# Sigmoid attention layer followed by a routed top-two expert feed-forward

A Trainium2 kernel in raw Bass, and a series of changes to it. Each change is traced through the code, then its result is given.

The kernel runs sigmoid attention for four batches, routes each token to two experts, and combines the two expert results with gates, layer norms and residuals. With the shapes of the check there are `NT` = 32 token columns, `FT` = 39 expert tiles per half, and `PARTS` = 8 final parts of `FP` = 4 columns. In the final phase the sync queue loads a part's two results into `two[q % 4]`, the scalar engine scales them by `gates`, gpsimd adds them into `fo[q % 2]`, and the vector engine takes statistics and builds `fz[q % 4]`. Parts 0 to 3 run beside the last expert tiles through `final_beside`, and parts 4 to 7 run in `final_after`, where `both_std` handles one part's first norm and the previous part's second norm together. Engines are ordered by counted semaphores such as `z_loaded`, `weighted`, `mixed`, `f_added`, `f_var` and `f_root`.

## The inputs

The reference program's inputs, by name, type and shape:

~~~text
L0_attn_x: float32 [4, 1024, 128]
L0_attn_Wq: float32 [128, 128]
L0_attn_bq: float32 [128]
L0_attn_Wk: float32 [128, 128]
L0_attn_bk: float32 [128]
L0_attn_Wv: float32 [128, 128]
L0_attn_bv: float32 [128]
L0_attn_Wo: float32 [128, 128]
L0_attn_bo: float32 [128]
L0_attn_layerscale: float32 [128]
L0_ffn_gate_w: float32 [8, 128]
L0_ffn_expert_bias: float32 [8]
L0_ffn_w_up: float32 [8, 512, 128]
L0_ffn_w_down: float32 [8, 128, 512]
~~~

## The kernel

This version passes the check below. Parts that the changes do not touch are left out, as marked.

~~~python
from contextlib import ExitStack
import numpy as np
import concourse.bass as bass
from concourse import mybir
F32 = mybir.dt.float32
F32R = mybir.dt.float32r
I32 = mybir.dt.int32
U32 = mybir.dt.uint32
ALU = mybir.AluOpType
ACT = mybir.ActivationFunctionType
AX = mybir.AxisListType
P = 128
LN_EPS = 1e-5
GATE_EPS = 1e-6
class Count:
    def __init__(self, sem):
        self.sem, self.n = sem, 0
    def up(self, ins):
        self.n += 1
        ins.then_inc(self.sem, 1)
    def settle(self, eng, ins):
        self.up(ins)
        eng.wait_ge(self.sem, self.n)
def build_program(nc, x, Wq, bq, Wk, bk, Wv, bv, Wo, bo, layerscale, gate_w, expert_bias, w_up, w_down, out):
    B, S, D = x.shape
    E, I, _ = w_up.shape
    assert D == P and S % 512 == 0 and I == 512
    BT = S // P
    NT = B * BT
    HALVES = 2
    HT = NT // HALVES
    HB = B // HALVES
    TOPK = 2
    FT = (HT * P * TOPK + E * (P - 1)) // P
    TILES = HALVES * FT
    STEPS = TILES + 3
    UNROLL = 4
    PEEL = 21
    LOOP = (FT - 6 - PEEL) // UNROLL - 1
    AFTER = PEEL + UNROLL * LOOP
    BESIDE = FT + 8
    LATE = AFTER - 3
    ROUTED_AT = 16
    ROWS_AT = 1
    PACK = UNROLL + 3
    IC = I // P
    QG = S // 512
    GT = 512 // P
    LOG_S = float(np.log(np.float32(S)))
    K_SCALE = float(1.0 / np.sqrt(np.float32(D)))
    REC = D + 2
    xs = [nc.dram_tensor(f"sorted_x{h}", [FT * P, REC], F32, kind="Internal").ap() for h in range(HALVES)]
    zs_dram = [nc.dram_tensor(f"results{h}", [TOPK * (HT + FT) * P, D], F32, kind="Internal").ap() for h in range(HALVES)]
    x_t = x.rearrange("b (t p) d -> p (b t) d", p=P)
    out_t = out.rearrange("b (t p) d -> p (b t) d", p=P)
    with ExitStack() as ctx:
        def sb(name, shape, dt=F32):
            return ctx.enter_context(nc.sbuf_tensor(name, shape, dt))
        def sem(name):
            return ctx.enter_context(nc.semaphore(name))
        X = sb("X", [P, NT, D])
# ... lines 62 to 89 left out
        QK = sb("QK", [P, BT, 2, P])
        V = sb("V", [P, 2, BT, D])
# ... lines 92 to 96 left out
        L = sb("L", [P, NT, E])
# ... lines 98 to 102 left out
        r_f = sb("r_f", [P, 2, 2, BT])
        eps = sb("eps", [P, 1])
        std_f = sb("std_f", [P, BT])
        r_qkp = sb("r_qkp", [P, 3, BT])
        nv, ntm = (sb(n, [P, 3 * BT]) for n in ("newton_v", "newton_t"))
# ... lines 108 to 113 left out
        kk = sb("kk", [P, HT])
        oh = [sb(f"oh{k}", [P, HT, E]) for k in range(TOPK)]
        ra = sb("ra", [P, HT, E])
        rb = sb("rb", [P, HT, E])
        ED = sb("ED", [P, HT, E + 1])
# ... lines 119 to 123 left out
        ntile = sb("ntile", [P, E])
        endt = sb("endt", [P, E])
        base = sb("base", [P, E])
        ext = sb("ext", [P, FT, E])
        exf = sb("exf", [P, FT])
        exp_packed = sb("exp_packed", [P, FT])
        experts = sb("experts", [P, HALVES, FT], I32)
        gates = sb("gates", [P, HALVES, TOPK, HT])
        slots_f = sb("slots_f", [P, HT])
        slots = sb("slots", [P, HALVES, TOPK, HT], U32)
        tile_first = sb("tile_first", [P, HALVES, FT])
        goes_to = sb("goes_to", [P, FT, 2])
        rows_f = sb("rows_f", [P, FT])
        rows = sb("rows", [P, HALVES, FT], U32)
        xin = sb("xin", [P, 4, D])
        xT_hi = sb("xT_hi", [P, 2, P], F32R)
        xT_lo = sb("xT_lo", [P, 2, P], F32R)
        hid = probs[:, 0, :].rearrange("p (a i) -> p a i", a=2)
        hT_hi = kT_hi[:, 0, :].rearrange("p (a i) -> p a i", a=2)
        hT_lo = kT_lo[:, 0, :].rearrange("p (a i) -> p a i", a=2)
        yo = sb("yo", [P, 4, D])
        yo_late = QK[:, :, :, :].rearrange("p t a d -> p (t a) d")
        FP = BT // 2
        PARTS = NT // FP
        v_flat = V[:, :, :, :].rearrange("p a t d -> p (a t d)").rearrange("p (t k d) -> p t k d", k=TOPK, d=D)
        two = [buf[:, a * FP:(a + 1) * FP, :, :] for buf in (QK, v_flat) for a in range(2)]
        fo = [proj[:, a * FP:(a + 1) * FP, :] for a in range(2)]
        oT_flat = oT[:, :].rearrange("p (t d) -> p t d", d=D)
        xn2T_flat = xn2T[:, :].rearrange("p (t d) -> p t d", d=D)
        fz = [buf[:, a * FP:(a + 1) * FP, :] for buf in (oT_flat, xn2T_flat) for a in range(2)]
        psS = ctx.enter_context(nc.psum_tensor("psS", [P, 2, S], F32))
        psO = ctx.enter_context(nc.psum_tensor("psO", [P, S], F32))
        psW = ctx.enter_context(nc.psum_tensor("psW", [P, 2, 512], F32))
        psU = psS[:, 0, :].rearrange("p (a n) -> p a n", a=2)
        psH = psS[:, 1, :].rearrange("p (a n) -> p a n", a=2)
        psX = psO[:, 0:P]
        psY = psO[:, 512:512 + 2 * D]
        x_loaded = [sem(f"x_loaded{b}") for b in range(B)]
        w_loaded = sem("w_loaded")
        row_loaded = sem("row_loaded")
        gate_loaded = sem("gate_loaded")
        scale_loaded = sem("scale_loaded")
        squares = sem("squares")
        up_loaded = [sem(f"up_loaded{i}") for i in range(2)]
        dn_loaded = [sem(f"dn_loaded{i}") for i in range(2)]
        cleared = sem("cleared")
        consts = sem("consts")
        weights_ready = sem("weights_ready")
        step_done = sem("step_done")
# ... lines 173 to 202 left out
        late_scattered = sem("late_scattered")
        z_loaded = [sem(f"z_loaded{q}") for q in range(PARTS)]
        weighted = sem("weighted")
        mixed = sem("mixed")
        f_var = sem("f_var")
        f_root = sem("f_root")
# ... lines 209 to 211 left out
        final_ready = sem("final_ready")
        stored = [sem(f"stored{q}") for q in range(PARTS)]
        s_dve, s_pool = sem("dve_own"), sem("pool_own")
        def front(b):
            return {1: [("qkv", b, t) for t in range(3, 6)], 2: [("qkv", b, t) for t in range(6, BT)],
                    3: [("kT", b, 0), ("kT", b, 1)], 4: [("qT", b, 0), ("qT", b, 1)]}
        def back(b):
            later = int(b == B - 2)
            early = int(b == HB - 1)
            return {1 + later: [("pj", b, 0)], 2 + later: [("pj", b, 1)], 7 - early: [("nT", b, 0), ("nT", b, 1), ("lg", b, 0)]}
        def weights_of(J):
            b, j = divmod(J, BT)
            n = {0: 0, 1: 1, 5: 2, 6: 3}.get(j)
            return [] if n is None else [("wu" if n % 2 == 0 else "wd", 2 * b + n // 2, 0)]
        def own_work(b):
            later = int(b == B - 1)
            return {2 + later: [("std_qkp", b + 1)], 3 + later: [("scale_q", b + 1), ("residual", b - 1)], 4 + later: [("stats_n", b - 1)],
                    6 + later - int(b == HB): [("norm_n", b - 1)]}
        CHOOSE = ("choose_first", "choose_second", "choose_both")
        SLOTS = ("expert_bases", "tokens_places", "token_slots", "tile_experts", "pack_experts", "gates")
# ... lines 232 to 237 left out
        NJ = B * BT
        for J in range(NJ):
            b, j = divmod(J, BT)
            plan.append(("scores", J, None))
            if b > 0 and not (b == B - 1 and j == BT - 1):
                plan += [("step", J, st) for st in back(b - 1).get(j, [])]
            if b + 1 < B:
                plan += [("step", J, st) for st in front(b + 1).get(j, [])]
            plan += [("step", J, st) for st in weights_of(J)]
            plan += [("own", w, None) for w in own_work(b).get(j, [])]
            if j == BT - 1 and b + 2 < B:
                plan += [("step", J, ("xT", b + 2, g)) for g in range(QG)] + [("own", ("stats_x", b + 2), None)]
            if j == BT - 2 and b == HB:
                plan += [("own", (w, 0), None) for w in CHOOSE]
            if j == BT - 1 and b == HB:
                plan += [("step", J, ("rt", 0, 0))] + [("own", (w, 0), None) for w in SLOTS[:3]]
            if j == 0 and b == HB + 1:
                plan += [("own", (w, 0), None) for w in SLOTS[3:]]
            if J > 0:
                plan.append(("pv", J - 1, None))
            if j == 0 and b + 1 < B:
                plan += [("step", J, ("qkv", b + 1, t)) for t in range(3)]
        plan.append(("pv", NJ - 1, None))
        plan += [("step", NJ, s) for s in back(B - 2)[BT - 1]]
        plan += [("step", NJ, s) for s in (("pj", B - 1, 0), ("pj", B - 1, 1))]
        LAST = tuple(f"last_{n}" for n in range(10))
# ... lines 264 to 272 left out
        final_beside = {}
        for q in range(PARTS // 2):
            for n, kinds in {-3: ["mix a"], -2: ["mix b"], 0: ["stat"], 1: ["std a"], 2: ["std b"], 3: ["add"], 4: ["stat2"], 5: ["std2 a"],
                             6: ["std2 b"], 7: ["norm2 a"], 8: ["norm2 b"]}.items():
                final_beside.setdefault(BESIDE + 8 * q + n, []).extend([(kind, q) for kind in kinds])
        final_after = [("mix a", PARTS // 2), ("mix b", PARTS // 2)]
        for c in range(PARTS // 2, PARTS + 1):
            final_after += [(kind, q) for kind, q in (("mix a", c + 1), ("mix b", c + 1), ("add", c - 1)) if PARTS // 2 <= q < PARTS]
            final_after.append(("both_std", c))
            if PARTS // 2 <= c - 1 < PARTS:
                final_after += [("norm2 a", c - 1), ("norm2 b", c - 1)]
        READERS = {"wa": "A", "gt": "V", "wv": "A", "wb": "A", "wc": "A", "xT": "A", "qkv": "V", "qT": "AV", "kT": "AV", "pj": "V",
# ... lines 285 to 292 left out
        def bank(s):
            return psW[:, number[s] % 2, :]
        def wdn_parts(e):
            return wdn[:, 2 * e * I:2 * (e + 1) * I].rearrange("p (c a h) -> p c a h", a=2, h=D)
        def late(t):
            return LATE <= t < FT
        def outputs(t):
            return yo_late[:, t - LATE, :] if late(t) else yo[:, t % 4, :]
        def ring_uses(t):
            return len([u for u in range(t % 4, t, 4) if not late(u)])
        def columns_of_round(c):
            return (0 if c < PARTS else FP), (2 * FP if c > PARTS // 2 else FP)
        def r_first(q):
            return r_f[:, q % 2, :, 0:FP]
        def r_second(q):
            return r_f[:, (q + 1) % 2, :, FP:2 * FP]
        block = ctx.enter_context(nc.Block())
        @block.sync
        def _(sp):
            def load_column(i, r):
                return sp.dma_start(b_col[:, i:i + 1], r.rearrange("(d a) -> d a", a=1))
# ... lines 314 to 331 left out
            def load_results(q):
                h = q * FP // HT
                if q * FP % HT == 0:
                    sp.wait_ge(late_scattered, 16 * (FT - LATE))
                    for t in (range(LATE - 4, LATE) if h == 0 else range(TILES - 4, TILES)):
                        sp.wait_ge(y_scattered[t % 4], 16 * (ring_uses(t) + 1))
                if q >= 4:
                    sp.wait_ge(mixed, q - 3)
                t = q * FP % HT
                src = zs_dram[h][TOPK * t * P:TOPK * (t + FP) * P, :].rearrange("(t p k) d -> p t k d", p=P, k=TOPK)
                sp.dma_start(two[q % 4], src).then_inc(z_loaded[q], 16)
            def store_final(q):
                sp.wait_ge(final_ready, q + 1)
                sp.dma_start(out_t[:, q * FP:(q + 1) * FP, :], fz[q % 4]).then_inc(stored[q], 16)
            def load(t, k=0):
                h, i = divmod(t, FT)
                if i == 0:
                    sp.wait_ge(scattered[h], 16 * HT * TOPK)
                if t >= UNROLL:
                    sp.wait_ge(xT_done, UNROLL * k + t - UNROLL + 1)
                sp.dma_start(xin[:, t % 4, :], xs[h][bass.ds(UNROLL * P * k + i * P, P), 0:D]).then_inc(xin_loaded[t % 4], 16)
                if i == 3 and t < PEEL or i == 3 and h > 0:
                    if h > 0:
                        sp.wait_ge(rows_found, h)
                    sp.dma_start(goes_to[:, :, :], xs[h].rearrange("(r p) d -> p r d", p=P)[:, :, D:D + 2]).then_inc(goes_loaded, 16)
# ... lines 357 to 361 left out
            for t in range(AFTER, STEPS):
                if t + 6 < TILES:
                    load(t + 6)
                if t == FT + 3:
                    for q in range(PARTS // 2):
                        load_results(q)
                for kind, q in final_beside.get(t - 1, []):
                    if kind == "norm2 b":
                        store_final(q)
            for q in range(PARTS // 2, PARTS):
                load_results(q)
            for q in range(PARTS // 2, PARTS):
                store_final(q)
            for q in range(PARTS):
                sp.wait_ge(stored[q], 16)
        @block.gpsimd
        def _(pool):
# ... lines 379 to 383 left out
            own.settle(pool, pool.memset(no_token[:, :, :], 0.0))
            pool.iota(no_token[:, 0, D:D + 1], pattern=[[0, 1]], base=TOPK * HT * P, channel_multiplier=TOPK,
                      allow_small_or_imprecise_dtypes=True).then_inc(consts, 1)
            own.settle(pool, pool.memset(ones[:, :], 1.0))
            pool.affine_select(out=before[:, :], in_=ones[:, :], compare_op=ALU.is_gt, fill=0.0, base=0,
                               pattern=[[1, P]], channel_multiplier=-1).then_inc(consts, 1)
            pool.memset(eps[:, :], LN_EPS)
            pool.memset(neg_log_s[:, :], -LOG_S).then_inc(consts, 1)
            for e in range(E):
# ... lines 393 to 396 left out
            pool.memset(seg[:, :].rearrange("p (e t) -> p e t", t=HT)[:, :, 0:1], 0.0).then_inc(consts, 1)
            own.settle(pool, pool.iota(slots_f[:, :], pattern=[[TOPK * P, HT]], base=0, channel_multiplier=TOPK,
                                       allow_small_or_imprecise_dtypes=True))
            for h in range(HALVES):
# ... lines 401 to 403 left out
            def scatter(h, t):
                for c in range(TOPK):
                    pool.indirect_dma_start(xs[h][:, :], bass.IndirectOffsetOnAxis(ap=slots[:, h, c, t:t + 1], axis=0),
                                            rec[:, h * HT + t, :], None).then_inc(scattered[h], 16)
            def scatter_y(h, i):
                t = h * FT + i
                pool.wait_ge(yo_ready, t + 1)
                pool.indirect_dma_start(zs_dram[h][:, :], bass.IndirectOffsetOnAxis(ap=rows[:, h, i:i + 1], axis=0),
                                        outputs(t), None).then_inc(late_scattered if late(t) else y_scattered[t % 4], 16)
            pool.wait_ge(cleared, 16 * HALVES)
            pool.wait_ge(xn2_ready, QG * HB)
            pool.wait_ge(routed, 1)
            for t in range(HT):
                scatter(0, t)
            pool.wait_ge(rows_found, 1)
            turn = ROUTED_AT - 3
            done = 0
            for i in range(LATE):
                if i == turn:
                    pool.wait_ge(xn2_ready, QG * B)
                    pool.wait_ge(routed, HALVES)
                if i >= turn:
                    for t in range(done, min(HT, 2 + (i - turn))):
                        scatter(1, t)
                        done = t + 1
                scatter_y(0, i)
            for t in range(done, HT):
                scatter(1, t)
            for i in range(LATE, FT):
                scatter_y(0, i)
            pool.wait_ge(rows_found, 2)
            def final_piece(kind, q):
                T0, fin = q * FP, fz[q % 4]
                if kind == "mix b":
                    pool.wait_ge(weighted, q + 1)
                    if q >= 2:
                        pool.wait_ge(f_added, q - 1)
                    pool.tensor_tensor(fo[q % 2], two[q % 4][:, :, 0, :], two[q % 4][:, :, 1, :], ALU.add).then_inc(mixed, 1)
                elif kind == "norm2 b":
                    pool.wait_ge(f_norm2, q + 1)
                    pool.tensor_tensor(fin, fin, X[:, T0:T0 + FP, :], ALU.add).then_inc(final_ready, 1)
            for i in range(FT):
                scatter_y(1, i)
                for piece in final_beside.get(FT + i + 3, []):
                    final_piece(*piece)
            for piece in final_after:
                final_piece(*piece)
        @block.scalar
        def _(act):
            def act_step(s):
                kind, b, g = s
                W = bank(s)
                if kind == "qkv" and b == 0:
                    act.wait_ge(dve_drained, dve_at[s])
                    for a, unused in enumerate((proj[:, g, :], oT[:, g * P:(g + 1) * P])):
                        ins = act.activation(unused, QK[:, g, a, :], ACT.Square, accum_out=ss[:, a, g:g + 1])
                    ins.then_inc(squares, 1)
                if "A" not in READERS[kind]:
# ... lines 462 to 485 left out
            EXP_AT = "gates"
            def route_exp(h):
                act.wait_ge(exp_in, h + 1)
                act.activation(ED[:, :, :], ED[:, :, :], ACT.Exp).then_inc(exp_out, 1)
            def own_work_of_act(name, b):
                if name == "scale_q" and b < B:
                    act.wait_ge(qk_std, b + 1)
                    for t in range(BT):
                        ins = act.activation(QK[:, t, 0, :], QK[:, t, 0, :], ACT.Copy, scale=r_qkp[:, 0, t:t + 1])
                        if t % GT == GT - 1:
                            ins.then_inc(qs_ready, 1)
                elif name == "norm_n" and b >= 0 or name in LAST[-2:]:
                    act.wait_ge(n_std, b + 1)
                    half = BT // 2
                    for t in {"norm_n": range(BT), LAST[-2]: range(half), LAST[-1]: range(half, BT)}[name]:
                        ins = act.activation(XN2[:, b * BT + t, :], X[:, b * BT + t, :], ACT.Identity, bias=r_nx[:, 1, t:t + 1],
                                             scale=r_nx[:, 0, t:t + 1])
                        if t % GT == GT - 1:
                            ins.then_inc(xn2_ready, 1)
            def expert_step(t, k=0):
                k4 = UNROLL * k
                if 0 <= t < TILES:
                    act.wait_ge(up_done, k4 + t + 1)
                    act.activation(hid[:, t % 2, :], psU[:, t % 2, :], ACT.Gelu).then_inc(hid_ready, 1)
                if t + 2 < TILES:
                    act.wait_ge(xT_done, k4 + t + 3)
                    act.activation(xT_hi[:, t % 2, :], psX, ACT.Copy).then_inc(xhi_ready, 1)
                if 0 <= t - 1 < TILES:
                    act.wait_ge(hT_done, k4 + t)
                    act.activation(hT_hi[:, (t - 1) % 2, :], psH[:, (t - 1) % 2, :], ACT.Copy).then_inc(hhi_ready, 1)
            def final_piece(kind, q):
                h, T0 = q * FP // HT, q * FP % HT
                half = range(FP // 2) if kind[-1] == "a" else range(FP // 2, FP)
                if kind in ("mix a", "mix b"):
                    act.wait_ge(z_loaded[q], 16)
                    for t in half:
                        for c in range(TOPK):
                            z = two[q % 4][:, t, c, :]
                            ins = act.activation(z, z, ACT.Copy, scale=gates[:, h, c, T0 + t:T0 + t + 1])
                    if kind == "mix b":
                        ins.then_inc(weighted, 1)
                elif kind in ("norm2 a", "norm2 b"):
                    act.wait_ge(f_std2, q + 1)
                    r = r_second(q)
                    for t in half:
                        ins = act.activation(fz[q % 4][:, t, :], fz[q % 4][:, t, :], ACT.Identity, bias=r[:, 1, t:t + 1], scale=r[:, 0, t:t + 1])
                    if kind == "norm2 b":
                        ins.then_inc(f_norm2, 1)
                elif kind == "both_std":
                    act.wait_ge(f_var, q - PARTS // 2 + 1)
                    lo, hi = columns_of_round(q)
                    act.activation(std_f[:, lo:hi], mv[:, lo:hi, 1], ACT.Sqrt, bias=eps[:, 0:1]).then_inc(f_root, 1)
            for what, J, s in plan:
                if what == "own":
                    if J[0] == EXP_AT:
                        route_exp(J[1])
                    else:
                        own_work_of_act(*J)
                elif what == "scores":
                    b, j = divmod(J, BT)
                    if J == 0:
                        act.wait_ge(consts, 4)
                    act.wait_ge(scores_done, J + 1)
                    if J >= 2:
                        act.wait_ge(pv_done, J - 1)
                    act.activation(probs[:, J % 2, :], psS[:, J % 2, :], ACT.Sigmoid, bias=neg_log_s[:, 0:1],
                                   scale=r_k[:, b % 2, j:j + 1]).then_inc(probs_ready, 1)
                elif what == "pv":
                    if J % BT == BT - 1:
                        act.wait_ge(pv_done, J + 1)
                        if J // BT > 0:
                            act.wait_ge(step_done, number[("pj", J // BT - 1, 1)] + 1)
                        act.activation(oT[:, :], psO[:, :], ACT.Copy).then_inc(oT_ready, 1)
                elif what == "expert":
                    if J == 0:
                        expert_step(-2)
                        expert_step(-1)
                    expert_step(J)
                else:
                    act_step(s)
            with act.Fori(0, LOOP) as k:
                for u in range(UNROLL):
                    expert_step(PEEL + u, k)
            for t in range(AFTER, STEPS):
                expert_step(t)
                for piece in final_beside.get(t, []):
                    final_piece(*piece)
            for piece in final_after:
                final_piece(*piece)
        @block.tensor
        def _(pe):
            pe.wait_ge(consts, 5)
            def split3(dst, lhs, rhs, start=True, stop=True):
                pe.matmul(dst, lhs[0], rhs[0], start=True, stop=False)
                pe.matmul(dst, lhs[0], rhs[1], start=False, stop=False)
                return pe.matmul(dst, lhs[1], rhs[0], start=False, stop=True)
            def pe_step(s):
                kind, b, g = s
                W = bank(s)
                if number[s] >= 2:
                    last = steps[number[s] - 2]
                    if "A" in READERS[last[0]]:
                        pe.wait_ge(act_drained, act_at[last])
                    if "V" in READERS[last[0]]:
                        pe.wait_ge(dve_drained, dve_at[last])
                cols = slice(g * 512, (g + 1) * 512)
                if kind == "wa":
                    pe.wait_ge(w_loaded, 16 * 4)
                    pe.wait_ge(weights_ready, 1)
                    for i, (w, c) in enumerate(((0, centre), (1, centre), (3, centre_ls))):
                        ins = pe.matmul(W[:, i * P:(i + 1) * P], wnat[:, w, :], c[:, :], start=True, stop=True)
                elif kind == "wv":
# ... lines 598 to 619 left out
                elif kind in ("qT", "kT"):
                    if kind == "qT":
                        pe.wait_ge(qs_ready, QG * b + g + 1)
                    else:
                        pe.wait_ge(dve_drained, dve_at[("qkv", b, BT - 1)])
                    for t in range(GT):
# ... lines 626 to 666 left out
            def pv(J):
                b, j = divmod(J, BT)
                pe.wait_ge(probs_ready, J + 1)
                if j == 0 and b > 0:
                    pe.wait_ge(oT_ready, b)
                for g in range(QG):
                    cols = slice(g * 512, (g + 1) * 512)
                    ins = pe.matmul(psO[:, cols], V[:, b % 2, j, :], probs[:, J % 2, cols], start=(j == 0), stop=(j == BT - 1))
                ins.then_inc(pv_done, 1)
            def turn_x(t, k, loads):
                pe.wait_ge(xin_loaded[t % 4], 16 * k + loads)
                if t > 0:
                    pe.wait_ge(xlo_ready, UNROLL * k + t)
                pe.transpose(psX, xin[:, t % 4, :], ident[:, :]).then_inc(xT_done, 1)
            def up(t, k, off):
                pe.wait_ge(xlo_ready, UNROLL * k + t + 1)
                dst, w = psU[:, t % 2, :], bass.ds(off, I)
                pe.matmul(dst, xT_hi[:, t % 2, :], wup_hi[:, w], start=True, stop=False)
                pe.matmul(dst, xT_hi[:, t % 2, :], wup_lo[:, w], start=False, stop=False)
                pe.matmul(dst, xT_lo[:, t % 2, :], wup_hi[:, w], start=False, stop=True).then_inc(up_done, 1)
            def turn_h(t, k):
                pe.wait_ge(hid_ready, UNROLL * k + t + 1)
                for c in range(IC):
                    ins = pe.transpose(psH[:, t % 2, c * P:(c + 1) * P], hid[:, t % 2, c * P:(c + 1) * P], ident[:, :])
                ins.then_inc(hT_done, 1)
            def down(t, k, off):
                pe.wait_ge(hlo_ready, UNROLL * k + t + 1)
                if t > 0:
                    pe.wait_ge(yo_ready, UNROLL * k + t)
                for c in range(IC):
                    w = wdn[:, bass.ds(off * 2 + c * 2 * D, 2 * D)]
                    pe.matmul(psY, hT_hi[:, t % 2, c * P:(c + 1) * P], w, start=(c == 0), stop=False)
                    ins = pe.matmul(psY, hT_lo[:, t % 2, c * P:(c + 1) * P], w, start=False, stop=(c == IC - 1))
                ins.then_inc(down_done, 1)
            def expert_step(t, k, offs):
                if 0 <= t < TILES:
                    up(t, k, offs[1])
                if t + 2 < TILES:
                    turn_x(t + 2, k, 16 * ((t + 2) // 4 + 1))
                if 0 <= t - 3:
                    down(t - 3, k, offs[0])
                if 0 <= t - 1 < TILES:
                    turn_h(t - 1, k)
            def offsets(h, i, n):
                packed = pe.value_load(experts[0:1, h, bass.ds(i, 1)], min_val=0, max_val=E ** PACK - 1)
                return [pe.snap(((packed >> (3 * u)) & (E - 1)) * I) for u in range(n)]
            known = {}
            def straight_step(t):
                for tile in (t - 3, t):
                    if 0 <= tile < TILES and tile not in known:
                        h, i = divmod(tile, FT)
                        if i == 0:
                            pe.wait_ge(experts_ready, h + 1)
                        for old in [o for o in known if o < t - 3]:
                            del known[old]
                        known.update(zip(range(tile, TILES), offsets(h, i, min(PACK, FT - i))))
                expert_step(t, 0, (known.get(t - 3), known.get(t)))
# ... lines 724 to 747 left out
        def _(dve):
            own = Count(s_dve)
            def rsqrt(dst, src, scale, n):
                rsqrt_start(dst, src, scale, n)
                newton(dst, n, 2)
            def rsqrt_start(dst, src, scale, n):
                v = nv[:, 0:n]
                own.settle(dve, dve.tensor_scalar(v, src, scale, LN_EPS, ALU.mult, ALU.add))
                own.settle(dve, dve.tensor_scalar(dst.bitcast(I32), v.bitcast(I32), -0.5, float(0x5f3759df), ALU.mult, ALU.add))
                own.settle(dve, dve.tensor_scalar(v, v, -0.5, None, ALU.mult))
                newton(dst, n, 1)
            def newton(dst, n, times):
                v, t = nv[:, 0:n], ntm[:, 0:n]
                for _ in range(times):
                    own.settle(dve, dve.tensor_tensor(t, dst, dst, ALU.mult))
                    own.settle(dve, dve.tensor_tensor(t, t, v, ALU.mult))
                    own.settle(dve, dve.scalar_tensor_tensor(out=dst, in0=t, scalar=1.5, in1=dst, op0=ALU.add, op1=ALU.mult))
            def stats_of(src, n, at=0):
                for t in range(n):
                    ins = dve.bn_stats(bst[:, at + t, :], src[:, t, :])
                own.settle(dve, ins)
                for t in range(n):
                    ins = dve.bn_aggr(mv[:, at + t, :], bst[:, at + t, :])
                own.settle(dve, ins)
            def std_of_stats(r, lo, hi):
                rsqrt_start(r[:, 0, :], mv[:, lo:hi, 1], 1.0, hi - lo)
                end_of_std(r, lo, hi)
            def end_of_std(r, lo, hi):
                newton(r[:, 0, :], hi - lo, 2)
                own.settle(dve, dve.scalar_tensor_tensor(out=r[:, 1, :], in0=mv[:, lo:hi, 0], scalar=-1.0, in1=r[:, 0, :], op0=ALU.mult, op1=ALU.mult))
            def own_work_of_dve(name, b):
# ... lines 779 to 801 left out
                elif name == "residual" and b >= 0:
                    for t in range(BT):
                        T = b * BT + t
# ... lines 805 to 827 left out
            def centre_weights():
                dve.wait_ge(scale_loaded, 16)
                dve.wait_ge(consts, 1)
                own.settle(dve, dve.tensor_scalar(centre_ls[:, :], centre[:, :], b_col[:, 4:5], None, ALU.mult))
                dve.engine_nop().then_inc(weights_ready, 1)
            def dve_step(s):
                kind, b, g = s
                W = bank(s)
# ... lines 836 to 843 left out
                elif kind == "qkv":
# ... lines 845 to 855 left out
                    dve.wait_ge(dve_drained, dve_at[s])
                    for a in range(2) if b > 0 else []:
                        ins = dve.tensor_tensor_reduce(out=scrap[:, a, :], in0=QK[:, g, a, :], in1=QK[:, g, a, :], scale=1.0, scalar=0.0,
                                                       op0=ALU.mult, op1=ALU.add, accum_out=ss[:, a, g:g + 1])
# ... lines 860 to 894 left out
            def over_e(v):
                return v.unsqueeze(2).to_broadcast([P, HT, E])
            def over_t(v):
                return v.unsqueeze(1).to_broadcast([P, HT, E])
            def pick(src, best, one_hot):
                own.settle(dve, dve.tensor_reduce(best, src, AX.X, ALU.max))
                own.settle(dve, dve.tensor_tensor(rb[:, :, :], src, over_e(best), ALU.is_equal))
                own.settle(dve, dve.tensor_tensor(rb[:, :, :], rb[:, :, :], over_t(desc[:, :]), ALU.mult))
                own.settle(dve, dve.tensor_reduce(kk[:, :], rb[:, :, :], AX.X, ALU.max))
                own.settle(dve, dve.tensor_tensor(one_hot, over_e(kk[:, :]), over_t(desc[:, :]), ALU.is_equal))
            def route(name, h):
# ... lines 906 to 933 left out
                elif name == "token_slots":
                    for k in range(TOPK):
                        own.settle(dve, dve.tensor_tensor(rb[:, :, :], ra[:, :, :], oh[k][:, :, :], ALU.mult))
                        own.settle(dve, dve.tensor_reduce(slots_f[:, :], rb[:, :, :], AX.X, ALU.add))
# ... lines 938 to 945 left out
                elif name == "pack_experts":
# ... lines 947 to 951 left out
                    dve.engine_nop().then_inc(experts_ready, 1)
                elif name == "gates":
                    dve.wait_ge(exp_out, h + 1)
                    own.settle(dve, dve.tensor_reduce(zs[:, :], ED[:, :, 0:E], AX.X, ALU.add))
                    own.settle(dve, dve.tensor_scalar(zs[:, :], zs[:, :], GATE_EPS, 1.0, ALU.mult, ALU.add))
                    own.settle(dve, dve.tensor_tensor(zs[:, :], zs[:, :], ED[:, :, E], ALU.add))
                    own.settle(dve, dve.reciprocal(gates[:, h, 0, :], zs[:, :]))
                    own.settle(dve, dve.tensor_tensor(gates[:, h, 1, :], gates[:, h, 0, :], ED[:, :, E], ALU.mult))
            def expert_step(t, k=0):
                k4 = UNROLL * k
                if t + 2 < TILES:
                    dve.wait_ge(xhi_ready, k4 + t + 3)
                    dve.tensor_tensor(xT_lo[:, t % 2, :], psX, xT_hi[:, t % 2, :].bitcast(F32), ALU.subtract).then_inc(xlo_ready, 1)
                if 0 <= t - 3:
                    dve.wait_ge(down_done, k4 + t - 2)
                    if t - 3 >= 4 and not late(t - 3):
                        dve.wait_ge(y_scattered[(t - 3) % 4], 16 * k + 16 * ring_uses(t - 3))
                    dve.tensor_reduce(outputs(t - 3), psY.rearrange("p (a d) -> p d a", a=2), AX.X, ALU.add).then_inc(yo_ready, 1)
                if 0 <= t - 1 < TILES:
                    par = (t - 1) % 2
                    dve.wait_ge(hhi_ready, k4 + t)
                    dve.tensor_tensor(hT_lo[:, par, :], psH[:, par, :], hT_hi[:, par, :].bitcast(F32), ALU.subtract).then_inc(hlo_ready, 1)
            def find_rows(h):
                dve.wait_ge(goes_loaded, 16 * (h + 1))
                own.settle(dve, dve.tensor_tensor(rows_f[:, :], goes_to[:, :, 1], tile_first[:, h, :], ALU.not_equal))
                own.settle(dve, dve.tensor_tensor(rows_f[:, :], rows_f[:, :], goes_to[:, :, 0], ALU.add))
                own.settle(dve, dve.scalar_tensor_tensor(out=goes_to[:, :, 1], in0=goes_to[:, :, 1], scalar=0.0, in1=tix[:, :],
                                                         op0=ALU.is_equal, op1=ALU.mult))
                own.settle(dve, dve.scalar_tensor_tensor(out=rows[:, h, :], in0=goes_to[:, :, 1], scalar=float(TOPK * P), in1=rows_f[:, :],
                                                         op0=ALU.mult, op1=ALU.add))
                dve.engine_nop().then_inc(rows_found, 1)
            def final_piece(kind, q):
                h, T0 = q * FP // HT, q * FP % HT
                half = PARTS // 2
                if kind == "stat":
                    dve.wait_ge(mixed, q + 1)
                    stats_of(fo[q % 2], FP)
                elif kind == "add":
                    if q >= 4:
                        dve.wait_ge(stored[q - 4], 16)
                    for t in range(FP):
                        ins = dve.scalar_tensor_tensor(out=fz[q % 4][:, t, :], in0=fo[q % 2][:, t, :], scalar=r_first(q)[:, 0, t:t + 1],
                                                       in1=XN2[:, q * FP + t, :], op0=ALU.mult, op1=ALU.add)
                    ins.then_inc(f_added, 1)
                elif kind == "stat2":
                    dve.wait_ge(f_added, q + 1)
                    stats_of(fz[q % 4], FP, at=FP)
                elif kind == "std a":
                    rsqrt_start(r_first(q)[:, 0, :], mv[:, 0:FP, 1], 1.0, FP)
                elif kind == "std b":
                    end_of_std(r_first(q), 0, FP)
                elif kind == "std2 a":
                    if q >= 2:
                        dve.wait_ge(f_norm2, q - 1)
                    rsqrt_start(r_second(q)[:, 0, :], mv[:, FP:2 * FP, 1], 1.0, FP)
                elif kind == "std2 b":
                    end_of_std(r_second(q), FP, 2 * FP)
                    dve.engine_nop().then_inc(f_std2, 1)
                elif kind == "both_std":
                    lo, hi = columns_of_round(q)
                    if q < PARTS:
                        dve.wait_ge(mixed, q + 1)
                        for t in range(FP):
                            ins = dve.bn_stats(bst[:, t, :], fo[q % 2][:, t, :])
                    if q > half:
                        dve.wait_ge(f_added, q)
                        for t in range(FP):
                            ins = dve.bn_stats(bst[:, FP + t, :], fz[(q - 1) % 4][:, t, :])
                    own.settle(dve, ins)
                    for t in range(lo, hi):
                        ins = dve.bn_aggr(mv[:, t, :], bst[:, t, :])
                    own.settle(dve, ins)
                    dve.engine_nop().then_inc(f_var, 1)
                    r, v, t = r_f[:, q % 2, :, lo:hi], nv[:, lo:hi], ntm[:, lo:hi]
                    own.settle(dve, dve.tensor_scalar(v, mv[:, lo:hi, 1], LN_EPS, -0.5, ALU.add, ALU.mult))
                    if q > half:
                        dve.wait_ge(f_norm2, q - 2)
                    dve.wait_ge(f_root, q - half + 1)
                    own.settle(dve, dve.reciprocal(r[:, 0, :], std_f[:, lo:hi]))
                    own.settle(dve, dve.tensor_tensor(t, r[:, 0, :], r[:, 0, :], ALU.mult))
                    own.settle(dve, dve.tensor_tensor(t, t, v, ALU.mult))
                    own.settle(dve, dve.scalar_tensor_tensor(out=r[:, 0, :], in0=t, scalar=1.5, in1=r[:, 0, :], op0=ALU.add, op1=ALU.mult))
                    own.settle(dve, dve.scalar_tensor_tensor(out=r[:, 1, :], in0=mv[:, lo:hi, 0], scalar=-1.0, in1=r[:, 0, :],
                                                             op0=ALU.mult, op1=ALU.mult))
                    if q > half:
                        dve.engine_nop().then_inc(f_std2, 1)
            centre_weights()
            for what, J, s in plan:
                if what == "own" and J[0] in LAST:
                    last_batch(LAST.index(J[0]))
                elif what == "own":
                    (route if J[0] in CHOOSE + SLOTS else own_work_of_dve)(*J)
                elif what in ("step", "setup"):
                    dve_step(s)
# ... lines 1046 to 1063 left out
_INS = ['L0_attn_x', 'L0_attn_Wq', 'L0_attn_bq', 'L0_attn_Wk', 'L0_attn_bk', 'L0_attn_Wv', 'L0_attn_bv', 'L0_attn_Wo',
        'L0_attn_bo', 'L0_attn_layerscale', 'L0_ffn_gate_w', 'L0_ffn_expert_bias', 'L0_ffn_w_up', 'L0_ffn_w_down']
def kernel(**inputs):
# ... lines 1067 to 1072 left out
    for name in _INS:
        a = _np.ascontiguousarray(inputs[name])
        arrays[f"in_{name}_dram"] = a
        args.append(nc.dram_tensor(f"in_{name}_dram", a.shape, _mybir.dt.from_np(a.dtype), kind="ExternalInput").ap())
    shape = inputs['L0_attn_x'].shape
    args.append(nc.dram_tensor("out_0_dram", shape, _mybir.dt.float32, kind="ExternalOutput").ap())
# ... lines 1079 to 1082 left out
~~~

## The check

Each version is built for the chip and then run in the instruction-level simulator with its race detector on. The run must end, and the outputs must be finite and agree with the reference within bounds. A version can fail by a data race (a PSUM bank conflict among them), a semaphore race, a deadlock, NaN or inf, wrong values, a read of memory that it has not written, or a refusal by the build. The simulator fills memory that was never written with NaN and refuses most reads of bytes that still belong to an earlier tile.

## Change 1, to the kernel above

~~~diff
--- before.py
+++ after.py
@@ -145,6 +145,7 @@
         yo_late = QK[:, :, :, :].rearrange("p t a d -> p (t a) d")
         FP = BT // 2
         PARTS = NT // FP
+        DVE_ADDS = PARTS // 2
         v_flat = V[:, :, :, :].rearrange("p a t d -> p (a t d)").rearrange("p (t k d) -> p t k d", k=TOPK, d=D)
         two = [buf[:, a * FP:(a + 1) * FP, :, :] for buf in (QK, v_flat) for a in range(2)]
         fo = [proj[:, a * FP:(a + 1) * FP, :] for a in range(2)]
@@ -434,7 +435,7 @@
             pool.wait_ge(rows_found, 2)
             def final_piece(kind, q):
                 T0, fin = q * FP, fz[q % 4]
-                if kind == "mix b":
+                if kind == "mix b" and q != DVE_ADDS:
                     pool.wait_ge(weighted, q + 1)
                     if q >= 2:
                         pool.wait_ge(f_added, q - 1)
@@ -519,7 +520,7 @@
                 if kind in ("mix a", "mix b"):
                     act.wait_ge(z_loaded[q], 16)
                     for t in half:
-                        for c in range(TOPK):
+                        for c in range(TOPK if q != DVE_ADDS else 1):
                             z = two[q % 4][:, t, c, :]
                             ins = act.activation(z, z, ACT.Copy, scale=gates[:, h, c, T0 + t:T0 + t + 1])
                     if kind == "mix b":
@@ -1009,8 +1010,17 @@
                     dve.engine_nop().then_inc(f_std2, 1)
                 elif kind == "both_std":
                     lo, hi = columns_of_round(q)
+                    if q == DVE_ADDS:
+                        dve.wait_ge(weighted, q + 1)
+                        dve.wait_ge(mixed, q)
+                        for t in range(FP):
+                            ins = dve.scalar_tensor_tensor(out=fo[q % 2][:, t, :], in0=two[q % 4][:, t, 1, :],
+                                                           scalar=gates[:, h, 1, T0 + t:T0 + t + 1], in1=two[q % 4][:, t, 0, :],
+                                                           op0=ALU.mult, op1=ALU.add)
+                        own.settle(dve, ins)
+                    elif q < PARTS:
+                        dve.wait_ge(mixed, q)
                     if q < PARTS:
-                        dve.wait_ge(mixed, q + 1)
                         for t in range(FP):
                             ins = dve.bn_stats(bst[:, t, :], fo[q % 2][:, t, :])
                     if q > half:
~~~

The change leaves part `DVE_ADDS` out of the gpsimd addition, lets the scalar engine scale only its first result, and has the vector engine scale the second and add both in `both_std`. Two things are to be checked: whether every remaining wait on `mixed` matches a count that now skips one part, and whether the vector engine's accesses to `two[q % 4]` and `fo[q % 2]` are ordered against the other engines'.

gpsimd raises `mixed` once per "mix b", now for seven of the eight parts, with part 4 left out. `load_results` waits for `q - 3`, counts 1 to 4, and "stat" waits for `q + 1` with q from 0 to 3; parts 0 to 3 still supply these. In `both_std`, round 4 waits for 4, and rounds 5, 6 and 7 wait for 5, 6 and 7, which are parts 5, 6 and 7 in the shortened count. No wait asks for 8.

For part 4 the scalar engine waits on `z_loaded[4]`, which covers both results, scales result 0, and raises `weighted` to 5. The vector engine waits for that 5 before it reads `two[0]`, and no later part reloads the buffer. gpsimd last wrote `fo[0]` for part 2, inside `mixed` at 4. It writes it next for part 6, behind `pool.wait_ge(f_added, q - 1)`, the 5 that the vector engine's "add" of part 4 raises. `own.settle(dve, ins)` stands ahead of `bn_stats`. Each result meets its gate once.

Verdict: it passes the check.

Result: the version passed the check.

## Change 2, on top of change 1

~~~diff
--- before.py
+++ after.py
@@ -520,7 +520,7 @@
                 if kind in ("mix a", "mix b"):
                     act.wait_ge(z_loaded[q], 16)
                     for t in half:
-                        for c in range(TOPK if q != DVE_ADDS else 1):
+                        for c in range(TOPK):
                             z = two[q % 4][:, t, c, :]
                             ins = act.activation(z, z, ACT.Copy, scale=gates[:, h, c, T0 + t:T0 + t + 1])
                     if kind == "mix b":
~~~

The change makes the scalar engine's mix pieces scale both results of every part, part `DVE_ADDS` included. Two things are to be checked: whether `weighted` orders all the scalar engine's writes to `two[q % 4]` before the vector engine reads them, and whether each result of part `DVE_ADDS` is multiplied by its entry of `gates` exactly once on its way into `fo[q % 2]`.

`weighted` is raised by the last activation of "mix b", which for part 4 is now `t` = 3, `c` = 1, the eighth scaling of that part. The scalar engine's queue is a strict FIFO, so the seven others stand ahead of it. `both_std` with q = 4 opens with `dve.wait_ge(weighted, q + 1)`, a count of 5. The vector engine therefore reads `two[0]` after all eight in-place writes, and this place holds.

The scalar engine overwrites `two[0][:, t, 1, :]` with the result times `gates[:, h, 1, ...]`. The vector engine then passes that tile as `in0` with `scalar=gates[:, h, 1, T0 + t:T0 + t + 1]` and multiplies again. `fo[0]` becomes g0·z0 + g1²·z1.

`route` forms g1 as `ED[:, :, E]` over a sum that holds 1 and `ED[:, :, E]`, so g1 is below 1 and the second expert is weighted too weakly. The norms that follow cannot restore the ratio of the two terms. Part 4 is columns 16 to 19, rows 0 to 511 of batch 2, and those outputs are wrong.

Verdict: it gives wrong values.

Result: the version gave wrong values.

~~~text
output 0 (4, 1024, 128): relative error 3.765e-02 (under 2e-2 is asked for); farthest at (2, 401, 25): -0.43954095244407654 for 0.6023294925689697
~~~

## Change 3, on top of change 1

~~~diff
--- before.py
+++ after.py
@@ -546,6 +546,7 @@
                     b, j = divmod(J, BT)
                     if J == 0:
                         act.wait_ge(consts, 4)
+                        act.activation(std_f[:, 0:1], eps[:, 0:1], ACT.Sigmoid)
                     act.wait_ge(scores_done, J + 1)
                     if J >= 2:
                         act.wait_ge(pv_done, J - 1)
@@ -559,6 +560,7 @@
                         act.activation(oT[:, :], psO[:, :], ACT.Copy).then_inc(oT_ready, 1)
                 elif what == "expert":
                     if J == 0:
+                        act.activation(std_f[:, 0:1], eps[:, 0:1], ACT.Gelu)
                         expert_step(-2)
                         expert_step(-1)
                     expert_step(J)
@@ -571,6 +573,7 @@
                 expert_step(t)
                 for piece in final_beside.get(t, []):
                     final_piece(*piece)
+            act.activation(std_f[:, 0:1], eps[:, 0:1], ACT.Sqrt)
             for piece in final_after:
                 final_piece(*piece)
         @block.tensor
~~~

The change adds three one-column scalar-engine activations, Sigmoid, Gelu and Sqrt, that read `eps` and write `std_f[:, 0:1]` ahead of the scores, expert and `final_after` work. Two things are to be checked: whether the wait on `consts` covers the memset of `eps` before its first read, and whether every value the vector engine reads from `std_f` comes from the `both_std` activation of its round.

`pool.memset(eps[:, :], LN_EPS)` stands directly ahead of the memset of `neg_log_s`, which carries `.then_inc(consts, 1)`. The Trainium skill's "GPSIMD Engine Reference" says that a core starts an instruction after its share of the one before, and that completion takes all eight cores, so a count that covers `neg_log_s` covers `eps`. `act.wait_ge(consts, 4)` is the guard ahead of `bias=neg_log_s[:, 0:1]`. The batch 0 "qkv" steps, on which the first scores depend, also wait for `dve_drained`, behind matmuls that follow `pe.wait_ge(consts, 5)`. The Sigmoid comes after both, and the Gelu and Sqrt later on the same queue.

The vector engine reads `std_f[:, lo:hi]` in `both_std` behind `f_root` at 1 to 5 for rounds 4 to 8. Only the round's own Sqrt raises it, over the same `lo:hi`; the three new activations raise nothing. The last of them precedes "mix b" of part 4, whose `weighted` leads the vector engine to raise `f_var`, for which the round 4 Sqrt waits. Column 0 is therefore overwritten before any read.

Verdict: it passes the check.

Result: the version passed the check.

## Change 4, on top of change 3

~~~diff
--- before.py
+++ after.py
@@ -573,7 +573,6 @@
                 expert_step(t)
                 for piece in final_beside.get(t, []):
                     final_piece(*piece)
-            act.activation(std_f[:, 0:1], eps[:, 0:1], ACT.Sqrt)
             for piece in final_after:
                 final_piece(*piece)
         @block.tensor
~~~

The change removes the one-column Sqrt activation into `std_f[:, 0:1]` that stood before the scalar engine's `final_after` pieces. Two things are to be checked: whether the Sqrt in `both_std` gives correct results without an earlier Sqrt activation, and whether `both_std` itself writes every column of `std_f[:, lo:hi]` before `f_root` lets the vector engine read it.

The first Sqrt is now `act.activation(std_f[:, lo:hi], mv[:, lo:hi, 1], ACT.Sqrt, bias=eps[:, 0:1])` in round 4. Its operands are `mv`, settled before `f_var` rises, and `eps`. The removed instruction supplied neither. What it could bring forward is the table switch, and the Trainium skill's "ScalarE: Activation LUTs" says that the compiler back end puts a load before every activation that needs one. A missing earlier Sqrt therefore costs time at this place and leaves the function the same.

`columns_of_round` gives columns 0 to 4 for round 4, 0 to 8 for rounds 5 to 7, and 4 to 8 for round 8. In each round the scalar engine's output slice and the vector engine's `reciprocal` input are the same `std_f[:, lo:hi]`. The activation itself carries `.then_inc(f_root, 1)`, and the vector engine waits for `q - half + 1`, which is 1 to 5. The removed line carried no increment, so these counts stand. Every column read is written first, and column 0 needs no value from earlier.

Verdict: it passes the check.

Result: the version passed the check.

## Change 5, on top of change 3

~~~diff
--- before.py
+++ after.py
@@ -546,7 +546,6 @@
                     b, j = divmod(J, BT)
                     if J == 0:
                         act.wait_ge(consts, 4)
-                        act.activation(std_f[:, 0:1], eps[:, 0:1], ACT.Sigmoid)
                     act.wait_ge(scores_done, J + 1)
                     if J >= 2:
                         act.wait_ge(pv_done, J - 1)
~~~

The change removes the one-column Sigmoid activation into `std_f[:, 0:1]` that stood after the scalar engine's wait on `consts`. Two things are to be checked: whether the first Sigmoid into `probs` gives correct results with no earlier Sigmoid activation, and whether the remaining Gelu and Sqrt activations still read `eps` only after its memset.

The first Sigmoid is now the one into `probs[:, 0, :]`. It reads `psS` behind `act.wait_ge(scores_done, J + 1)`, its bias `neg_log_s` behind `act.wait_ge(consts, 4)`, and its scale from `r_k`; none of these came from the removed line, which wrote only `std_f[:, 0:1]`. A table load is placed ahead of every activation that needs one, so the function is Sigmoid without a forerunner. The two waits stay in place, and the removed line raised no semaphore.

The memset of `eps` is directly ahead of the memset of `neg_log_s` on gpsimd, whose cores each take instructions in order, so whatever orders the scores activation after `neg_log_s` orders it after `eps`. The first expert tile needs `scatter`, behind `pool.wait_ge(xn2_ready, QG * HB)`, a count of 4 that the scalar engine raises only with "norm_n" of batches 0 and 1. Its Gelu therefore stands behind those entries and the first scores. The Sqrt follows the whole plan. Both read a written `eps`.

Verdict: it passes the check.

Result: the version passed the check.

## Change 6, on top of change 1

~~~diff
--- before.py
+++ after.py
@@ -546,6 +546,7 @@
                     b, j = divmod(J, BT)
                     if J == 0:
                         act.wait_ge(consts, 4)
+                        act.activation(std_f[:, 0:1], eps[:, 0:1], ACT.Sigmoid)
                     act.wait_ge(scores_done, J + 1)
                     if J >= 2:
                         act.wait_ge(pv_done, J - 1)
~~~

The change adds one scalar-engine Sigmoid activation that reads `eps` and writes `std_f[:, 0:1]` after the wait on `consts` and before the first scores are handled. Two things are to be checked: whether column 0 of `std_f` is overwritten by `both_std` before the vector engine reads it, and whether `act.wait_ge(consts, 4)` guarantees that the memset of `eps` has finished.

Column 0 of `std_f` belongs to columns 0 to 4 in round 4 of `both_std`, and to 0 to 8 in rounds 5 to 7. In each, the scalar engine writes the whole slice with Sqrt and then raises `f_root`, and the vector engine's `reciprocal` waits for `f_root` at 1 to 4; round 8 reads columns 4 to 8. The new Sigmoid raises nothing, so it cannot satisfy that wait. It sits far ahead on the same FIFO queue, and the round 4 Sqrt waits for `f_var`, which follows the `weighted` increment of "mix b" for part 4. Its value is gone before any read.

On gpsimd the memset of `eps` is followed at once by that of `neg_log_s`, which raises `consts`. By the Trainium skill's "GPSIMD Engine Reference" each core takes instructions in order and completion needs all eight, so covering `neg_log_s` covers `eps`. `act.wait_ge(consts, 4)` guards the `neg_log_s` bias. Batch 0's "qkv" waits on `dve_drained`, needed for these scores, follow matmuls behind `pe.wait_ge(consts, 5)`. The Sigmoid reads a written `eps`.

Verdict: it passes the check.

Result: the version passed the check.

## Change 7, to the kernel above

~~~diff
--- before.py
+++ after.py
@@ -145,6 +145,7 @@
         yo_late = QK[:, :, :, :].rearrange("p t a d -> p (t a) d")
         FP = BT // 2
         PARTS = NT // FP
+        DVE_ADDS = PARTS // 2
         v_flat = V[:, :, :, :].rearrange("p a t d -> p (a t d)").rearrange("p (t k d) -> p t k d", k=TOPK, d=D)
         two = [buf[:, a * FP:(a + 1) * FP, :, :] for buf in (QK, v_flat) for a in range(2)]
         fo = [proj[:, a * FP:(a + 1) * FP, :] for a in range(2)]
@@ -434,7 +435,7 @@
             pool.wait_ge(rows_found, 2)
             def final_piece(kind, q):
                 T0, fin = q * FP, fz[q % 4]
-                if kind == "mix b":
+                if kind == "mix b" and q != DVE_ADDS:
                     pool.wait_ge(weighted, q + 1)
                     if q >= 2:
                         pool.wait_ge(f_added, q - 1)
@@ -519,7 +520,7 @@
                 if kind in ("mix a", "mix b"):
                     act.wait_ge(z_loaded[q], 16)
                     for t in half:
-                        for c in range(TOPK):
+                        for c in range(TOPK if q != DVE_ADDS else 1):
                             z = two[q % 4][:, t, c, :]
                             ins = act.activation(z, z, ACT.Copy, scale=gates[:, h, c, T0 + t:T0 + t + 1])
                     if kind == "mix b":
~~~

The change makes gpsimd skip its "mix b" addition for part `DVE_ADDS` and has the scalar engine scale only the first result of that part. Two things are to be checked: whether `fo[q % 2]` holds the gated sum of part `DVE_ADDS` when `bn_stats` reads it, and whether `mixed` reaches every count that `both_std` and `load_results` wait for.

gpsimd's "mix b" is the only printed line of the final phase that writes `fo`, and it now skips part 4. No other engine forms that sum. `bn_stats` in round 4 would read `fo[0]` as part 2 left it, which is a wrong value but no unordered access. It would show only when outputs are compared.

`mixed` now rises seven times, for parts 0 to 3 and 5 to 7. `load_results` asks for 1 to 4, which arrive. `both_std` still waits for `q + 1`: round 4 takes 5 from part 5, round 5 takes 6 from part 6 after "add" 4, and round 6 takes 7 from part 7 after "add" 5. Round 7 asks for 8, and no addition remains.

The vector engine stops there with `f_var` at 3. The scalar engine's round 7 waits for `f_var` at 4, so its "norm2 b" of part 6 never raises `f_norm2` to 7. gpsimd waits for that 7, and `store_final(6)` waits for `final_ready` at 7. All of them stay blocked, so the run never ends and the wrong sum is never compared.

Verdict: it deadlocks.

Result: the version deadlocked.

~~~text
DeadlockException: Deadlock detected!
simulate(): machine quiescent with 29 timeline(s) still parked — deadlock:
  core 0 I-1813: parked on SemWait { wait: SyncWait { sync_type: semaphore, id: 165, ant_name: Some("f_var"), wait_mode: sem_ge_imm, wait_value: Some(4), wait_reg: None }, receive_overhead_ns: 8 }
  core 0 I-1815: parked on DeviceAcquire { device: Engine { engine: Activation, component: WAIT_STAGE }, role: OTHER, parts: DeviceParts { mask: 65535, mode: 0 } }
  core 0 I-1816: parked on DeviceAcquire { device: Engine { engine: Activation, component: WAIT_STAGE }, role: OTHER, parts: DeviceParts { mask: 65535, mode: 0 } }
  core 0 I-1818: parked on DeviceAcquire { device: Engine { engine: Activation, component: WAIT_STAGE }, role: OTHER, parts: DeviceParts { mask: 65535, mode: 0 } }
[cut]
~~~
